# A change to a kernel

A Trainium2 kernel in raw Bass. Each change is traced through the code before it is run; then its result is given, and at the end why.

## The inputs

From the reference program:

~~~python
kernel_name = 'mk_prb_d1_jaxref_r8_8197c9'
_drawn_inputs = setup_inputs
def setup_inputs(seed: int=0):
    np.random.seed(seed)
    _w = jnp.asarray
    def _L0_attn_setup():
        import jax, jax.numpy as jnp
        import numpy as np
        D_MODEL = 256
        H = 16
        D_K = D_MODEL // H
        key = jax.random.key(seed)
        ks = jax.random.split(key, 9)
        b, n, d = (2, 256, D_MODEL)
        s = 1.0 / np.sqrt(d)
        return {'x': jax.random.normal(ks[0], (b, n, d), jnp.float32), 'Wq': jax.random.normal(ks[1], (d, d), jnp.float32) * s, 'bq': jax.random.normal(ks[2], (d,), jnp.float32) * 0.01, 'Wk': jax.random.normal(ks[3], (d, d), jnp.float32) * s, 'bk': jax.random.normal(ks[4], (d,), jnp.float32) * 0.01, 'Wv': jax.random.normal(ks[5], (d, d), jnp.float32) * s, 'bv': jax.random.normal(ks[6], (d,), jnp.float32) * 0.01, 'Wo': jax.random.normal(ks[7], (d, d), jnp.float32) * s, 'bo': jax.random.normal(ks[8], (d,), jnp.float32) * 0.01}
    _L0_attn_in = _L0_attn_setup()
    def _L0_ffn_setup():
        import jax, jax.numpy as jnp
        import numpy as np
        H = 256
        E = 16
        K = 4
        I = 176
        IS = 176 * 2
        B, S = (1, 128)
        key = jax.random.key(seed)
        ks = jax.random.split(key, 9)
        scale = 0.02
        return {'hidden_states': jax.random.normal(ks[0], (B, S, H), dtype=jnp.float32), 'gate_w': jax.random.normal(ks[1], (E, H), dtype=jnp.float32) * scale, 'w_gate': jax.random.normal(ks[2], (E, H, I), dtype=jnp.float32) * scale, 'w_up': jax.random.normal(ks[3], (E, H, I), dtype=jnp.float32) * scale, 'w_down': jax.random.normal(ks[4], (E, I, H), dtype=jnp.float32) * scale, 'sw_gate': jax.random.normal(ks[5], (H, IS), dtype=jnp.float32) * scale, 'sw_up': jax.random.normal(ks[6], (H, IS), dtype=jnp.float32) * scale, 'sw_down': jax.random.normal(ks[7], (IS, H), dtype=jnp.float32) * scale}
    _L0_ffn_in = _L0_ffn_setup()
    _d = {'L0_attn_x': _L0_attn_in['x'], 'L0_attn_Wq': _L0_attn_in['Wq'], 'L0_attn_bq': _L0_attn_in['bq'], 'L0_attn_Wk': _L0_attn_in['Wk'], 'L0_attn_bk': _L0_attn_in['bk'], 'L0_attn_Wv': _L0_attn_in['Wv'], 'L0_attn_bv': _L0_attn_in['bv'], 'L0_attn_Wo': _L0_attn_in['Wo'], 'L0_attn_bo': _L0_attn_in['bo'], 'L0_ffn_gate_w': _L0_ffn_in['gate_w'], 'L0_ffn_w_gate': _L0_ffn_in['w_gate'], 'L0_ffn_w_up': _L0_ffn_in['w_up'], 'L0_ffn_w_down': _L0_ffn_in['w_down'], 'L0_ffn_sw_gate': _L0_ffn_in['sw_gate'], 'L0_ffn_sw_up': _L0_ffn_in['sw_up'], 'L0_ffn_sw_down': _L0_ffn_in['sw_down']}
    _x0 = _d['L0_attn_x']
    _d['L0_attn_x'] = jax.random.normal(jax.random.fold_in(jax.random.key(seed), 1), (4, 1024, 256), dtype=_x0.dtype)
    del _x0
    return _d
def setup_inputs(seed=0):
    import zlib
    import numpy as np
    out = dict(_drawn_inputs(seed))
    spreads = {}
    factors = {'L0_attn_bq': 64.0,
     'L0_attn_bk': 64.0,
     'L0_attn_bv': 36.409,
     'L0_attn_bo': 39.848,
     'L0_ffn_gate_w': 8.0,
     'L0_ffn_w_gate': 8.0,
     'L0_ffn_w_up': 8.0,
     'L0_ffn_w_down': 7.998,
     'L0_ffn_sw_gate': 2.907,
     'L0_ffn_sw_up': 2.878,
     'L0_ffn_sw_down': 2.875,
     'L0_attn_Wq': 3.5,
     'L0_attn_Wk': 3.512,
     'L0_attn_Wv': 2.761}
    for name, (base, spread) in spreads.items():
        noise = np.random.default_rng([zlib.crc32(name.encode()), seed]).standard_normal(out[name].shape)
        drawn = base * np.exp(spread * noise) if base else spread * noise
        out[name] = jnp.asarray(drawn.astype(out[name].dtype))
    for name, factor in factors.items():
        out[name] = (out[name] * factor).astype(out[name].dtype)
    return out
~~~

## The kernel

This version passes the check below. Parts that the changes do not touch are left out, as marked.

~~~python
from contextlib import ExitStack
import concourse.bass as bass
from concourse import mybir
F32 = mybir.dt.float32
F16 = mybir.dt.float16
BF16 = mybir.dt.bfloat16
I32 = mybir.dt.int32
U32 = mybir.dt.uint32
ALU = mybir.AluOpType
ACT = mybir.ActivationFunctionType
AX = mybir.AxisListType
P = 128
XS = 64.0
WS = 256.0
HS = 8.0
PASSES = [(0, 0), (0, 1), (1, 0)]
# ... lines 17 to 23 left out
def token_mixer_with_experts(nc, x, wq, bq, wk, bk, wv, bv, wo, bo,
                             gate_w, w_gate, w_up, w_down, sw_gate, sw_up, sw_down, out):
    B, N, D = x.shape
    T = B * N
    E, _, I = w_gate.shape
    SH = sw_gate.shape[1] // I
    EW = E + SH
# ... lines 31 to 37 stand in the diff
    TPC = CH // P
    HG = H // 4
    NG = B * HG
    KT = N // P
    QC = N // CH
    UT = T * TOPK // P + E
    RS = UT * P
# ... lines 45 to 51 stand in the diff
    xcol_d = nc.dram_tensor("xcol_d", (TT, P, 4 * P), F16).ap()
    q_d = nc.dram_tensor("q_d", (B, HALVES, HG, 2, DK, 2, N), F16).ap()
    k_d = nc.dram_tensor("k_d", (B, HALVES, HG, 2, DK, 2, N), F16).ap()
    v_d = nc.dram_tensor("v_d", (B, HG, P, KT * VW), F32).ap()
    slot_d = nc.dram_tensor("slot_d", (RS, 2), I32).ap()
    acc_d = nc.dram_tensor("acc_d", (T + P, D), F32).ap()
    rsum_d = nc.dram_tensor("rsum_d", (2, 4, N), F32).ap()
    keep = ExitStack()
    with keep:
        def alloc(ctx):
            def sb(name, shape, dt=F32):
                return ctx.enter_context(nc.sbuf_tensor(name, shape, dt))
            def ps(name, shape, dt=F32):
                return ctx.enter_context(nc.psum_tensor(name, shape, dt))
            def sem(name):
                return ctx.enter_context(nc.semaphore(name))
            return sb, ps, sem
        sb, _, sem = alloc(keep)
        ident16 = sb("ident16", [P, P], F16)
# ... lines 71 to 77 stand in the diff
        logits = sb("logits", [P, TT, E])
        entry = sb("entry", [P, TT * TOPK, 2], I32)
        slot_i = sb("slot_i", [P, TT * TOPK], I32)
        tile_e = sb("tile_e", [1, UT], I32)
        Qs = sb("Qs", [P, NB, 2, N], F16)
        Ks = sb("Ks", [P, NB, 2, N], F16)
        Vs = sb("Vs", [P, NB, KT * VW + 2 * DK])
        qk_in = [sem(f"qk_in{i}") for i in range(NB)]
        v_in = [sem(f"v_in{i}") for i in range(NB)]
        s = Kernel()
        s.x, s.wq, s.bq, s.wk, s.bk, s.wv, s.bv, s.wo = x, wq, bq, wk, bk, wv, bv, wo
        s.bo, s.gate_w, s.w_gate, s.w_up, s.w_down, s.sw_gate, s.sw_up, s.sw_down = bo, gate_w, w_gate, w_up, w_down, sw_gate, sw_up, sw_down
        s.xf, s.out, s.xrow_d, s.xcol_d, s.q_d, s.k_d, s.v_d, s.slot_d = xf, out, xrow_d, xcol_d, q_d, k_d, v_d, slot_d
# ... lines 91 to 97 stand in the diff
        route(nc, s)
        attention_and_experts(nc, s)
class Kernel:
    pass
def wait_apart(eng, sem, value, passed):
    eng.wait_ge(sem, value)
    eng.sem_inc(passed, 1)
def load_keys_and_queries(sp, s, g):
    b, hg, buf = g // s.HG, g % s.HG, g % NB
    for e in range(2):
        for dst, src, blocks in ((s.Ks, s.k_d, ((0, 0), (1, 1), (2, 0))), (s.Qs, s.q_d, ((0, 0), (1, 0), (2, 1)))):
            for n, a in blocks:
                r = 64 * e + n * s.DK
                sp.dma_start(dst[r:r + s.DK, buf].rearrange("r j t -> r (j t)"),
                             src[b, a, hg, e].rearrange("r j t -> r (j t)")).then_inc(s.qk_in[buf], 16)
QK_LOADS = 12
def load_values(sp, s, g):
    b, hg, buf = g // s.HG, g % s.HG, g % NB
# ... lines 116 to 122 stand in the diff
    with ExitStack() as ctx:
        sb, ps, sem = s.alloc(ctx)
        w32 = sb("w32", [P, 3, HC, D])
        g32 = sb("g32", [E, D])
        w16 = sb("w16", [P, 3, 2, HC, D], F16)
        gT32 = sb("gT32", [P, HC, E])
        g16 = sb("g16", [P, 2, HC, E], F16)
# ... lines 130 to 136 stand in the diff
        XT = sb("XT", [P, 2, TPC, 2, HC, P], F16)
        st6 = sb("st6", [P, TPC, 6])
        mv = sb("mv", [P, TPC, 2])
# ... lines 140 to 145 left out
        F2 = sb("F2", [P, 4, HALVES, CH], F16)
        V = sb("V", [P, HG * TPC * 4, DK + 1])
        Vg = V[:, :, :].rearrange("p (g j h) e -> p g j h e", g=HG, j=TPC)
        tp = [ps(f"tp{i}", [P, 2, 4 * P], F16) for i in range(2)]
        qk = [ps(f"qk{i}", [P, CH]) for i in range(2)]
        vp = [ps(f"vp{i}", [P, 2, D]) for i in range(2)]
        lg = ps("lg", [P, TPC, E])
        gt = ps("gt", [P, HC, E])
        sp_passed = sem("sp_passed"); dve_passed = sem("dve_passed")
        const_set = sem("const_set"); const_made = sem("const_made"); wo_clear = sem("wo_clear"); wo_in = sem("wo_in")
        gu_in = [sem(f"gu_in{i}") for i in range(EPC)]; hi_made = sem("hi_made"); lo_made = sem("lo_made")
        w_in = sem("w_in"); w_scaled = sem("w_scaled"); b_in = sem("b_in"); w_hi = sem("w_hi"); w_lo = sem("w_lo"); v_ones = sem("v_ones"); k_ones = sem("k_ones"); half_made = sem("half_made"); b_scaled = sem("b_scaled")
        gt_done = sem("gt_done"); gt_out = sem("gt_out")
        x_in = [sem("x_in0"), sem("x_in1")]
        stats = sem("stats"); aggr = sem("aggr"); ve_done = sem("ve_done"); rv_done = sem("rv_done")
        rstd_done = sem("rstd_done"); nw_done = sem("nw_done"); xn_done = sem("xn_done"); xhi = sem("xhi"); xlo = sem("xlo")
        turned = sem("turned"); xt_done = sem("xt_done")
        qk_done = sem("qk_done"); f1_done = sem("f1_done"); f2_done = sem("f2_done"); v_done = sem("v_done"); v_out = sem("v_out")
        lg_done = sem("lg_done"); lg_out = sem("lg_out")
        xr_st = sem("xr_st"); xt_st = sem("xt_st"); qk_st = [sem(f"qk_st{i}") for i in range(4)]; v_st = sem("v_st")
# ... lines 166 to 179 left out
        def _(sp):
# ... lines 181 to 189 left out
            sp.dma_start(bvb[:, :], s.bv.rearrange("(a n) -> a n", a=1).broadcast_to([P, D])).then_inc(b_in, 16)
            sp.wait_ge(wo_clear, 1)
            for hg in range(HG):
                for h in range(4):
                    r = (4 * hg + h) * DK
                    sp.dma_start(s.woP[32 * h:32 * h + DK, hg, :], s.wo[r:r + DK, :]).then_inc(wo_in, 16)
            sp.dma_start(s.woP[DK:DK + 1, 0, :], s.bo.rearrange("(a n) -> a n", a=1)).then_inc(wo_in, 16)
# ... lines 197 to 200 left out
            def step(c, p, first, last):
# ... lines 202 to 204 left out
                for i in range(4):
# ... lines 206 to 208 left out
                    sp.dma_start(dst[bass.ds(b, 1), :, 2 * m:2 * m + 2, :, :, :, p * CH:(p + 1) * CH]
# ... lines 210 to 212 left out
                wait_apart(sp, v_out, 2 * HG * (c + 1), sp_passed)
                b = c // 2 if isinstance(c, int) else (c - p) // 2
                w = TPC * s.VW
                sp.dma_start(s.v_d[bass.ds(b, 1), :, :, p * w:(p + 1) * w].rearrange("o g p x -> p (o g) x"),
                             V[:, :, :].rearrange("p (g x) e -> p g (x e)", g=HG)).then_inc(v_st, 16)
            store_rows(0, 0)
            over_steps(sp, step)
            sp.wait_ge(wo_in, 16 * (4 * HG + 1))
            sp.wait_ge(xr_st, 16 * NCH)
            sp.wait_ge(xt_st, 16 * NCH)
            for i in range(4):
                sp.wait_ge(qk_st[i], 16 * NCH)
            sp.wait_ge(v_st, 16 * NCH)
        @block.gpsimd
        def _(pool):
            def load_x(p, src):
                pool.dma_start(X[:, p], src.rearrange("(j p) d -> p j d", p=P)).then_inc(x_in[p], 16)
# ... lines 230 to 243 stand in the diff
                last = pool.affine_select(out=t[:, :], in_=t[:, :], compare_op=ALU.not_equal, fill=1.0, base=0,
                                          pattern=[[-1, P]], channel_multiplier=1)
            last.then_inc(const_made, 1)
            for n in range(SH):
                c = slice(n * I, (n + 1) * I)
                load_expert(n, s.sw_gate[:, c], s.sw_up[:, c], s.sw_down[c, :])
            pool.memset(V[:, :, DK:DK + 1], 1.0).then_inc(v_ones, 1)
# ... lines 251 to 256 left out
            def halves(t, compare, fill, sign):
                for e in range(2):
                    part = t[64 * e:64 * e + 64]
                    pool.affine_select(out=part, in_=part, compare_op=compare, fill=fill, base=0,
# ... lines 261 to 267 left out
            pool.affine_select(out=s.keepk[:, :], in_=s.keepk[:, :], compare_op=ALU.is_ge, fill=0.0, base=0,
                               pattern=[[1, P]], channel_multiplier=-1).then_inc(const_made, 1)
            pool.wait_ge(const_made, 2)
            def step(c, p, first, last):
                if not last:
                    pool.wait_ge(xn_done, TPC * (c + 1))
# ... lines 274 to 280 stand in the diff
        def one(t):
            return t.rearrange("p o c n -> p (o c) n")
# ... lines 283 to 289 stand in the diff
                act.wait_ge(rv_done, c + 1)
                act.activation(rstd[:, :], rv[:, :], ACT.Sqrt, scale=XS * XS).then_inc(rstd_done, 1)
            def rows_high(c, p):
                for j in range(TPC):
# ... lines 294 to 296 left out
                    act.activation(XR[:, p, j, 0], XN[:, j], ACT.Copy).then_inc(xhi, 1)
            def columns(c, p):
                for j in range(TPC):
                    if j % 2 == 0:
                        act.wait_ge(turned, TPC * c + j + 2)
                    if j == 0 and not (isinstance(c, int) and c < 2):
                        act.wait_ge(xt_st, 16 * (c - 1))
                        act.wait_ge(v_done, 2 * (c - 1))
# ... lines 305 to 313 stand in the diff
                act.wait_ge(qk_done, 4 * c + i + 1)
                if i >= 2 or not (isinstance(c, int) and c == 0):
                    act.wait_ge(f2_done, 4 * c + i - 1)
                bias = bqk[:, i // 2, i % MO:i % MO + 1]
                act.activation(F[:, i % 2], qk[i % 2][:, :], ACT.Identity, scale=QS / (XS * WS), bias=bias)
                if not (isinstance(c, int) and c == 0):
                    act.wait_ge(qk_st[i], 16 * c)
                act.activation(F2[:, i, 0], qk[i % 2][:, :], ACT.Identity, scale=QS / (XS * WS),
                               bias=bias).then_inc(f1_done, 1)
            def step(c, p, first, last):
# ... lines 324 to 331 left out
                if more(p, last):
                    columns(c + 1, 1 - p)
                act.wait_ge(lg_done, c + 1)
                act.activation(s.logits[:, bass.ds(c * TPC, TPC), :], lg[:, :, :], ACT.Copy,
                               scale=1.0 / (XS * WS)).then_inc(lg_out, 1)
# ... lines 337 to 339 left out
            for i in range(2):
                for h in range(HC):
                    to = F[:, i, h * D:(h + 1) * D].rearrange("p (g e r j) -> p e g r j", g=HG, e=2, j=2)
                    of = w32[:, i, h].rearrange("p (g j e r) -> p e g r j", g=HG, e=2, j=2)
                    for e in range(2):
                        act.activation(to[:, e], of[:, e], ACT.Copy, scale=WS).then_inc(w_scaled, 1)
            for i in range(2):
                act.wait_ge(w_scaled, 2 * HC * (i + 1))
                act.activation(flat(w16[:, i, 0]), F[:, i], ACT.Copy).then_inc(w_hi, 1)
            act.activation(w16[:, 2, 0], w32[:, 2], ACT.Copy, scale=WS).then_inc(w_hi, 1)
            act.wait_ge(gt_out, 1)
            act.activation(g16[:, 0], gT32[:, :, :], ACT.Copy, scale=WS).then_inc(w_hi, 1)
# ... lines 352 to 358 left out
        def _(dve):
# ... lines 360 to 375 left out
            def normalise(c, p):
# ... lines 377 to 379 left out
                newton(c, 2, dve.tensor_scalar(nw[:, 2], nw[:, 1], -0.5 / (XS * XS), 1.5, ALU.mult, ALU.add))
                newton(c, 3, dve.tensor_tensor(rfin[:, :], rstd[:, :], nw[:, 2], ALU.mult))
                if not (isinstance(c, int) and c == 0):
                    dve.wait_ge(xlo, TPC * c)
                for j in range(TPC):
                    dve.tensor_scalar(XN[:, j], X[:, p, j], mv[:, j, 0:1], rfin[:, j:j + 1],
                                      ALU.subtract, ALU.mult).then_inc(xn_done, 1)
            def rows_low(c, p):
                for j in range(TPC):
                    dve.wait_ge(xhi, TPC * c + j + 1)
                    dve.tensor_tensor(XR[:, p, j, 1], XN[:, j], XR[:, p, j, 0], ALU.subtract).then_inc(xlo, 1)
            def low_half(c, i):
                dve.wait_ge(f1_done, 4 * c + i + 1)
                dve.tensor_tensor(F2[:, i, 1], F[:, i % 2], F2[:, i, 0], ALU.subtract).then_inc(f2_done, 1)
            def values(c, i):
# ... lines 395 to 397 left out
                for g in range(HG):
                    gc = slice(4 * g * DK, 4 * (g + 1) * DK)
                    dve.scalar_tensor_tensor(
                        out=Vg[:, g, 2 * i:2 * i + 2, :, 0:DK],
                        in0=vp[i][:, :, gc].rearrange("p j (h e) -> p j h e", h=4), scalar=1.0 / (XS * WS),
# ... lines 403 to 415 stand in the diff
                    variances(c + 1, 1 - p)
                low_half(c, 0)
                low_half(c, 1)
# ... lines 419 to 431 left out
            for i in range(2):
                dve.wait_ge(w_hi, i + 1)
                dve.tensor_tensor(flat(w16[:, i, 1]), F[:, i], flat(w16[:, i, 0]), ALU.subtract).then_inc(w_lo, 1)
            dve.wait_ge(w_hi, 3)
            dve.scalar_tensor_tensor(out=w16[:, 2, 1], in0=w32[:, 2], scalar=WS, in1=w16[:, 2, 0],
                                     op0=ALU.mult, op1=ALU.subtract).then_inc(w_lo, 1)
            dve.wait_ge(w_hi, 4)
            dve.scalar_tensor_tensor(out=g16[:, 1], in0=gT32[:, :, :], scalar=WS, in1=g16[:, 0],
                                     op0=ALU.mult, op1=ALU.subtract).then_inc(w_lo, 1)
            dve.wait_ge(b_in, 16 * (2 * HG + 2))
            dve.tensor_scalar(bqk[:, :, :], bqk[:, :, :], QS, None, ALU.mult).then_inc(b_scaled, 1)
# ... lines 443 to 448 left out
        def _(pe):
            def turn(c, p):
# ... lines 451 to 460 left out
            def step(c, p, first, last):
# ... lines 462 to 484 left out
                for i in range(2):
                    if began:
                        pe.wait_ge(v_out, 2 * HG * c)
# ... lines 488 to 495 left out
            pe.wait_ge(b_in, 16 * (2 * HG + 2))
# ... lines 497 to 503 left out
def route(nc, s):
    TT, E, TOPK, UT, RS = s.TT, s.E, s.TOPK, s.UT, s.RS
    with ExitStack() as ctx:
        sb, ps, sem = s.alloc(ctx)
# ... lines 508 to 550 left out
        const = sem("r_const"); step = sem("r_step"); expd = sem("r_exp"); mm = sem("r_mm")
        routed = sem("routed"); zeroed = sem("zeroed"); c0 = sem("r_c0")
# ... lines 553 to 556 left out
        def _(pool):
# ... lines 558 to 566 left out
            pool.iota(s.entry[:, :, 0], [[P, TT], [0, TOPK]], base=0, channel_multiplier=1).then_inc(c0, 1)
            pool.wait_ge(c0, 3)
            pool.dma_start(s.xrow_d[s.T:s.T + P, :], zrow[:, :]).then_inc(zeroed, 16)
# ... lines 570 to 575 left out
        def _(sp):
# ... lines 577 to 580 left out
        def _(act):
# ... lines 582 to 584 left out
        def _(pe):
# ... lines 586 to 594 left out
        def _(dve):
            done = [0]
            def then(ins):
                done[0] += 1
                ins.then_inc(step, 1)
                dve.wait_ge(step, done[0])
# ... lines 601 to 641 left out
            then(dve.tensor_tensor(base[:, :], tend[:, :], tiles_f[:, :], ALU.subtract))
            then(dve.tensor_scalar(base[:, :], base[:, :], float(P), None, ALU.mult))
# ... lines 644 to 646 left out
            then(dve.tensor_tensor(pk[:, :, :, :], place[:, :, :].rearrange("p (a t) e -> p a t e", a=1)
                                   .broadcast_to([P, TOPK, TT, E]), hot[:, :, :, :], ALU.mult))
# ... lines 649 to 653 left out
            then(dve.tensor_scalar(pt_f[:, :], pf, float(UT), None, ALU.mult))
            then(dve.scalar_tensor_tensor(out=slot_f[:, :], in0=hi_f[:, :], scalar=1.0 - P * UT, in1=pt_f[:, :],
                                          op0=ALU.mult, op1=ALU.add))
            then(dve.tensor_copy(s.slot_i[:, :], slot_f[:, :]))
            dve.wait_ge(mm, 5)
            dve.tensor_copy(s.tile_e[:, :], te_p[:, :, :].rearrange("p c t -> p (c t)")[:, 0:UT]).then_inc(routed, 1)
# ... lines 660 to 666 stand in the diff
        sb, ps, sem = s.alloc(ctx)
        PB = 3
        probs = sb("probs", [P, PB, 4 * CH])
        part = sb("part", [P, 2, 2, 2, 2, KT])
        rmax = sb("rmax", [P, 2, 4 * KT])
        nm = sb("nm", [4 * KT, 2, 2, P], F16)
        oe = sb("oe", [P, QC, CH])
        sums = sb("sums", [P, 4 * N // P])
        recs = sb("recs", [P, 4 * N // P])
        rb = sb("rb", [P, QC, CH])
        OT = sb("OT", [P, HG, N])
        YA = sb("YA", [P, KT, D])
        slots = sb("slots", [P, UT, 2], I32)
        GB, AHEAD = 8, 10
        XG = sb("XG", [P, GB, 2, HC, P], F16)
        XC = sb("XC", [P, 2, 2, HC, P], F16)
        xs = sb("xs", [P, 2, D])
# ... lines 684 to 691 stand in the diff
        smp = ps("smp", [P, 2, CH])
        stp = ps("stp", [P, 2, CH])
        pvp = ps("pvp", [P, CH])
        gup = ps("gup", [P, CH])
        turn = ps("turn", [P, CH])
# ... lines 697 to 703 stand in the diff
        last_tiles = [stp[:, 0, 0:D], stp[:, 1, 0:D], gup[:, 0:D], turn[:, 0:D]]
        SLOTS = 20
        ST = TT - KT
        SU = ST * SH
        NV = TT * SH + UT
# ... lines 709 to 721 left out
        STEPS = [(q, t, max(0, t * P - q * CH)) for q in range(QC) for t in range((q + 1) * CH // P)]
        NST = len(STEPS)
        DIAG = [st for st, (q, t, _) in enumerate(STEPS) if t * P >= q * CH]
        SCP = []
        for st, (_, _, q0) in enumerate(STEPS):
            SCP += [(st, (0, 1))] if CH - q0 <= CH // 2 else [(st, (0,)), (st, (1,))]
        assert len(SCP) == SLOTS and MP == TURN
        LAST = [max(n for n, x in enumerate(SCP) if x[0] == st) for st in range(NST)]
# ... lines 730 to 741 left out
        def fixed_work(g, n):
            st, pairs = SCP[n]
# ... lines 744 to 768 left out
        def half_after(b, h):
            last = (b + 1) * HG * SLOTS + PROJECT_FROM + h * KT + KT - 2
            return max(v - 1 - SU for v in range(SU + 1, SU + UT + 1) if second_slot[v] <= last)
        HALF_AFTER = {half_after(b, h): (b, h) for b in range(B - 1) for h in range(2)}
        assert len(HALF_AFTER) == 2 * (B - 1)
        assert second_slot[NV - KT // 2 * SH] < (NG - 1) * SLOTS + LAST_FROM
# ... lines 775 to 779 left out
        ALL_ADDS = (1 + UT // 2 + len(HALF_AFTER), UT // 2)
        a_const = sem("a_const")
        smax_done = sem("smax_done"); red_done = sem("red_done"); rmax_done = sem("rmax_done")
        mT_done = sem("mT_done"); nm_a = sem("nm_a"); nm_done = sem("nm_done"); nm_in = sem("nm_in")
        st_done = sem("st_done"); exp_done = sem("exp_done"); pv_done = sem("pv_done"); oe_done = sem("oe_done")
        sums_in = sem("sums_in"); rec_done = sem("rec_done"); rec_st = sem("rec_st"); rb_in = sem("rb_in")
        ot_done = sem("ot_done"); wo_done = sem("wo_done"); ya_done = sem("ya_done")
        scattered = sem("scattered"); sl_in = sem("sl_in")
        xg_in = [sem(f"xg_in{i}") for i in range(GB)]
        xc_in = [sem("xc_in0"), sem("xc_in1")]; xs_in = [sem("xs_in0"), sem("xs_in1")]
# ... lines 790 to 796 stand in the diff
        @block.gpsimd
        def _(pool):
# ... lines 799 to 804 stand in the diff
            pool.dma_start(s.out[T:T + P, :], YA[:, 0]).then_inc(added[0], 16)
            for i in range(TT * TOPK):
                pool.indirect_dma_start(s.slot_d, bass.IndirectOffsetOnAxis(ap=s.slot_i[:, i:i + 1], axis=0),
                                        s.entry[:, i, :], None).then_inc(scattered, 16)
            pool.wait_ge(scattered, 16 * TT * TOPK)
# ... lines 810 to 812 left out
            def gather(r):
# ... lines 814 to 816 left out
                pool.indirect_dma_start(XG[:, q].rearrange("p a c t -> p (a c t)"), None, s.xrow_d,
                                        bass.IndirectOffsetOnAxis(ap=slots[:, r, 0:1], axis=0)).then_inc(xg_in[q], 16)
            def scatter_add(r):
# ... lines 820 to 822 left out
                pool.indirect_dma_start((s.out, s.acc_d)[r % 2], bass.IndirectOffsetOnAxis(ap=slots[:, r, 0:1], axis=0),
# ... lines 824 to 856 left out
        def _(sp):
# ... lines 858 to 870 left out
            def spread_reciprocals(g):
# ... lines 872 to 874 left out
                for h in range(4):
                    sp.dma_start(rb[32 * h:32 * h + 32].rearrange("p q c -> p (q c)"),
                                 s.rsum_d[g % 2, h:h + 1, :].broadcast_to([32, N])).then_inc(rb_in, 16)
            def shared_columns(t):
                if t >= 2:
                    sp.wait_ge(gu_done, SH * (t - 1))
                sp.dma_start(XC[:, t % 2].rearrange("p a c t -> p (a c t)"), s.xcol_d[t]).then_inc(xc_in[t % 2], 16)
            def late_columns(t):
                sp.wait_ge(xp_done, UT - GB + t - ST + 1)
# ... lines 884 to 903 left out
            sp.wait_ge(a_const, 2)
            sp.dma_start(s.acc_d.rearrange("(t p) d -> p t d", p=P),
                         YA[:, 0:1].broadcast_to([P, TT + 1, D])).then_inc(cleared, 16)
            sp.dma_start(s.out[ST * P:T, :], s.xf[ST * P:T, :]).then_inc(cleared, 16)
# ... lines 908 to 935 left out
        def _(pe):
            def masks(banks, col, mask, halves):
                for a, begin, end in halves:
                    for e in range(2):
                        rows = slice(64 * e, 64 * e + 64)
# ... lines 941 to 943 left out
            def max_piece(g, m, banks, reduced):
# ... lines 945 to 952 left out
                for i, (t, k0, w, col) in enumerate(blocks):
                    for e in range(2):
                        rows = slice(64 * e, 64 * e + STK)
# ... lines 956 to 962 left out
            def turn_max(g):
                pe.wait_ge(rmax_done, g + 1)
                pe.transpose(mxp, rmax[:, g % 2, :], s.ident[:, :]).then_inc(mT_done, 1)
            def score_piece(g, n):
                st, pairs = SCP[n]
# ... lines 968 to 974 left out
                for i, j in enumerate(pairs):
                    for e in range(2):
                        rows = slice(64 * e, 64 * e + STM)
# ... lines 978 to 981 left out
            def values(g, st):
# ... lines 983 to 989 left out
                if st in DIAG:
                    pe.wait_ge(masked, len(DIAG) * g + DIAG.index(st) + 1)
                else:
                    pe.wait_ge(exp_done, SLOTS * g + LAST[st] + 1)
                for h in range(4):
                    o = t * VW + h * (DK + 1)
                    last = pe.matmul(pvp[32 * h:32 * h + 32, q0:CH], Vs[:, buf, o:o + 2 * DK],
                                     probs[:, st % PB, h * w:(h + 1) * w], start=t == 0,
                                     stop=t == (q + 1) * CH // P - 1, tile_position=(0, 32 * h))
                last.then_inc(pv_done, 1)
            def project_groups(bank, t, begin, end):
                for hg in range(begin, end):
                    last = pe.matmul(bank, OT[:, hg, t * P:(t + 1) * P], s.woP[:, hg, :],
                                     start=hg == 0, stop=hg == HG - 1)
                return last
            def project(b, t, youts):
                if t == 0:
                    pe.wait_ge(ot_done, QC * HG * (b + 1) - (1 if b == B - 1 else 0))
# ... lines 1008 to 1011 left out
                project_groups(wop if b < B - 1 else early, t, 0, HG).then_inc(wo_done, 1)
            def spread_sums(q):
                pe.wait_ge(inverted, q + 1)
                if q == 0:
                    pe.wait_ge(nm_done, NG)
                    pe.wait_ge(sel_made, 1)
# ... lines 1018 to 1027 stand in the diff
                q = r % GB
                pe.wait_ge(xg_in[q], 16 * (r // GB + 1))
                pe.wait_ge(hl_done, turned_h[0])
                if turned_rows[0]:
                    pe.wait_ge(xc_done, turned_rows[0])
                for a in range(2):
                    for h in range(HC):
                        o = (a * HC + h) * P
# ... lines 1036 to 1040 left out
            def expert_of(v):
                return experts[v - SU] if shared_of(v) is None else E + v % SH
            def gate_up(v):
                if v:
                    pe.wait_ge(hf_done, v)
                u = shared_of(v)
                if u is not None:
                    x = u // SH
                    if u % SH == 0:
# ... lines 1050 to 1053 left out
                    columns = XC[:, x % 2] if x < ST else XG[:, x - ST]
                else:
                    x = v - SU
                    pe.wait_ge(xc_done, x + 1)
                    columns = XC[:, x % 2]
                e = expert_of(v)
# ... lines 1060 to 1066 stand in the diff
            def turn_h(v):
                pe.wait_ge(hf_done, v + 1)
                if v:
                    pe.wait_ge(hl_done, v)
# ... lines 1071 to 1093 stand in the diff
            for m in range(MP):
                max_piece(0, m, (smp, stp)[m % 2], m - 1)
            turn_max(0)
# ... lines 1097 to 1099 left out
            for g in range(NG):
                for n in range(SLOTS):
# ... lines 1102 to 1107 left out
                    if a is not None and z is not None:
# ... lines 1109 to 1140 left out
            for i in range(KT // 2):
                project_groups(last_tiles[i], KT // 2 + i, HG - 1, HG).then_inc(wo_done, 1)
        @block.vector
        def _(dve):
# ... lines 1145 to 1150 left out
            def close_max(g):
                p = g % 2
                dve.wait_ge(red_done, MP * (g + 1))
                dve.tensor_tensor(rmax[:, p, :], part[:, p, 0].rearrange("p e j t -> p (e j t)"),
                                  part[:, p, 1].rearrange("p e j t -> p (e j t)"), ALU.max).then_inc(rmax_done, 1)
            def send_to_rows(g):
                p = g % 2
                dve.wait_ge(mT_done, g + 1)
                dve.tensor_scalar(nm[:, p, 0], mxp, -1.0 / ONES, None, ALU.mult).then_inc(nm_a, 1)
                dve.wait_ge(nm_a, g + 1)
                dve.scalar_tensor_tensor(out=nm[:, p, 1], in0=mxp, scalar=-1.0 / ONES, in1=nm[:, p, 0], op0=ALU.mult,
                                         op1=ALU.subtract).then_inc(nm_done, 1)
# ... lines 1163 to 1172 left out
            def normalise(g):
                b, hg = g // HG, g % HG
# ... lines 1175 to 1177 left out
                for q in range(QC):
                    dve.tensor_tensor(OT[:, hg, q * CH:(q + 1) * CH], rb[:, q], oe[:, q], ALU.mult).then_inc(ot_done, 1)
# ... lines 1180 to 1185 left out
            def normalise_last(q):
                dve.wait_ge(spread, q + 1)
                dve.wait_ge(oe_done, QC * (NG - 1) + q + 1)
                dve.tensor_tensor(OT[:, HG - 1, q * CH:(q + 1) * CH], smp[:, q, :], oe[:, q], ALU.mult).then_inc(ot_done, 1)
            def silu_times_up(v):
                dve.wait_ge(th_done, v + 1)
                dve.scalar_tensor_tensor(out=sg[:, :], in0=th[:, :], scalar=1.0, in1=gup[:, 0:I],
                                         op0=ALU.add, op1=ALU.mult).then_inc(sg_done, 1)
# ... lines 1194 to 1200 stand in the diff
                dve.tensor_tensor(h16[:, v % 2, 1].rearrange("i c t -> i (c t)"), hp,
                                  h16[:, v % 2, 0].rearrange("i c t -> i (c t)"), ALU.subtract).then_inc(hl_done, 1)
            def shared_out(t):
                if t >= ST:
                    dve.wait_ge(y_done, SH * (t + 1) + UT)
                    if (t - ST) % (KT // 2) == 0:
                        dve.wait_ge(added[0], 16 * (adds_before_half(B - 2, (t - ST) // (KT // 2)) + 1))
                    dve.tensor_scalar(YA[:, t - ST], yp, 1.0 / (HS * WS), None, ALU.mult).then_inc(yo_done, 1)
                    return
                dve.wait_ge(y_done, SH * (t + 1))
# ... lines 1211 to 1213 left out
                dve.scalar_tensor_tensor(out=Y[:, t % YB], in0=yp, scalar=1.0 / (HS * WS), in1=xs[:, t % 2],
                                         op0=ALU.mult, op1=ALU.add).then_inc(yo_done, 1)
# ... lines 1216 to 1224 left out
            def with_shared(t, bank):
                dve.wait_ge(yo_done, ST + UT + t + 1)
                dve.tensor_tensor(YA[:, t], bank, YA[:, t], ALU.add).then_inc(ya_done, 1)
            def mask_probs(g, st):
                w = CH - STEPS[st][2]
                block = probs[:, st % PB, 0:4 * w].rearrange("p (h w) -> p h w", h=4)[:, :, 0:P]
                dve.wait_ge(exp_done, SLOTS * g + LAST[st] + 1)
                dve.tensor_tensor(block, block, s.keepk[:, :].rearrange("p (h k) -> p h k", h=1).broadcast_to([P, 4, P]),
                                  ALU.min).then_inc(masked, 1)
            def after_second(v):
# ... lines 1235 to 1241 stand in the diff
            send_to_rows(0)
            for g in range(NG):
                for n in range(SLOTS):
                    a, z = FIRST.get((g, n)), SECOND.get((g, n))
                    if a is not None and z is not None:
# ... lines 1247 to 1250 left out
                        if n == TURN - 1:
                            close_max(g + 1)
                    if n == TURN and g + 1 < NG:
# ... lines 1254 to 1267 stand in the diff
                        normalise(g - 1)
                    if n == OUT0:
                        if g == NG - 1:
# ... lines 1271 to 1284 left out
        def _(act):
            def exps(g, n):
                st, pairs = SCP[n]
                w = CH - STEPS[st][2]
                act.wait_ge(st_done, SLOTS * g + n + 1)
                if n != LAST[st] or len(pairs) == 2:
                    if NST * g + st >= PB:
                        act.wait_ge(pv_done, NST * g + st - PB + 1)
                if len(pairs) == 2:
                    to = probs[:, st % PB, 0:4 * w].rearrange("p (j e w) -> p e j w", j=2, e=2)
                    of = stp[:, :, 0:2 * w].rearrange("p e (j w) -> p e j w", j=2)
                else:
                    j = pairs[0]
                    to = probs[:, st % PB, 2 * j * w:(2 * j + 2) * w].rearrange("p (e w) -> p e w", e=2)
                    of = stp[:, :, 0:w]
                act.activation(to, of, ACT.Exp, scale=float(DK) ** -0.5 / QS ** 2).then_inc(exp_done, 1)
            def gates(v):
                act.wait_ge(gu_done, v + 1)
                if v:
                    act.wait_ge(sg_done, v)
                act.activation(th[:, :], gup[:, 0:I], ACT.Tanh, scale=0.5 / (XS * WS)).then_inc(th_done, 1)
            def high_part(v):
                act.wait_ge(hT_done, v + 1)
# ... lines 1308 to 1313 stand in the diff
                act.activation(XC[:, r % 2].rearrange("p a c t -> p (a c t)"), xp, ACT.Copy).then_inc(xc_done, 1)
            def second_half(v):
                high_part(v)
                if v and shared_of(v - 1) is None:
                    routed_out(v - 1 - SU)
            def routed_out(r):
# ... lines 1320 to 1327 left out
                act.activation(Y[:, r % YB], yp, ACT.Copy, scale=weight).then_inc(yo_done, 1)
            for g in range(NG):
                for n in range(SLOTS):
                    a, z = FIRST.get((g, n)), SECOND.get((g, n))
                    if a is not None and z is not None:
                        second_half(z)
                    exps(g, n)
                    if a is not None:
                        if SU <= a + 1 < SU + UT:
                            columns(a + 1 - SU)
                        gates(a)
                    elif z is not None:
                        second_half(z)
_INS = ["L0_attn_x", "L0_attn_Wq", "L0_attn_bq", "L0_attn_Wk", "L0_attn_bk", "L0_attn_Wv", "L0_attn_bv",
        "L0_attn_Wo", "L0_attn_bo", "L0_ffn_gate_w", "L0_ffn_w_gate", "L0_ffn_w_up", "L0_ffn_w_down",
        "L0_ffn_sw_gate", "L0_ffn_sw_up", "L0_ffn_sw_down"]
def kernel(**inputs):
    import numpy as _np
    import concourse.bacc as _bacc
# ... lines 1347 to 1360 left out
~~~

## The check

Each version is built for the chip and then run in the instruction-level simulator with its race detector on. The run must end, and the outputs must be finite and agree with the reference within bounds. A version can fail by a data race, a semaphore race, a deadlock, NaN or inf, wrong values, a read of memory that it has not written, or a refusal by the build. The simulator fills memory that was never written with NaN and refuses most reads of bytes that still belong to an earlier tile.

## Change 1, to the kernel above

~~~diff
--- before.py
+++ after.py
@@ -31,7 +31,7 @@
     H, DK = 16, D // 16
     TOPK = 4
     HC = D // P
-    IP = I // 2
+    IT = I - P
     TT = T // P
     CH = 512
     NCH = T // CH
@@ -45,7 +45,7 @@
     STK = TERMS * DK
     STM = STK + 2
     VW = 4 * (DK + 1)
-    assert D == 256 and N % CH == 0 and I % 2 == 0 and DK == 16
+    assert D == 256 and N % CH == 0 and 0 < IT <= 48 and DK == 16
     nc.disable_value_cache = True
     xf = x.rearrange("b n d -> (b n) d")
     xrow_d = nc.dram_tensor("xrow_d", (T + P, 2 * D), F16).ap()
@@ -71,7 +71,7 @@
         idh = sb("idh", [P, 2, P], BF16)
         ident = sb("ident", [P, P])
         gu_w = sb("gu_w", [P, EW, 2, HC, 2 * I], F16)
-        dn_w = sb("dn_w", [IP, EW, 2, 2, D], F16)
+        dn_w = sb("dn_w", [P, EW, 3, D], F16)
         woP = sb("woP", [P, HG, D])
         maskq = sb("maskq", [P, 2, P], BF16)
         keepk = sb("keepk", [P, P])
@@ -91,7 +91,7 @@
         s.rsum_d, s.alloc, s.ident16, s.idh, s.ident, s.gu_w, s.dn_w, s.woP = rsum_d, alloc, ident16, idh, ident, gu_w, dn_w, woP
         s.maskq, s.keepk, s.logits, s.entry, s.slot_i, s.tile_e, s.B, s.N = maskq, keepk, logits, entry, slot_i, tile_e, B, N
         s.D, s.T, s.E, s.I, s.SH, s.EW, s.H, s.DK = D, T, E, I, SH, EW, H, DK
-        s.TOPK, s.HC, s.IP, s.TT, s.CH, s.NCH, s.TPC, s.HG = TOPK, HC, IP, TT, CH, NCH, TPC, HG
+        s.TOPK, s.HC, s.IT, s.TT, s.CH, s.NCH, s.TPC, s.HG = TOPK, HC, IT, TT, CH, NCH, TPC, HG
         s.NG, s.KT, s.QC, s.UT, s.RS, s.STK, s.STM = NG, KT, QC, UT, RS, STK, STM
         s.VW, s.Qs, s.Ks, s.Vs, s.qk_in, s.v_in, s.acc_d = VW, Qs, Ks, Vs, qk_in, v_in, acc_d
         prepare(nc, s)
@@ -116,7 +116,7 @@
     sp.dma_start(s.Vs[:, buf, 0:s.KT * s.VW], s.v_d[b, hg]).then_inc(s.v_in[buf], 16)
 def prepare(nc, s):
     D, E, HC, H, DK, TT, TPC, CH, NCH = s.D, s.E, s.HC, s.H, s.DK, s.TT, s.TPC, s.CH, s.NCH
-    I, IP, HG, SH = s.I, s.IP, s.HG, s.SH
+    I, IT, HG, SH = s.I, s.IT, s.HG, s.SH
     MO = D // P
     EPC = E // NCH
     assert EPC == SH == 2 and NCH % 2 == 0 and NCH >= 6 and s.QC == 2 and s.HG == 2 * MO
@@ -130,7 +130,7 @@
         bqk = sb("bqk", [P, 2, MO])
         bvb = sb("bvb", [P, D])
         gu = sb("gu_stage", [P, EPC, HC, 2, I])
-        dn = sb("dn_stage", [IP, EPC, 2, D])
+        dn = sb("dn_stage", [P, EPC, 2, D])
         X = sb("X", [P, 2, TPC, D])
         XN = sb("XN", [P, TPC, D])
         XR = sb("XR", [P, 2, TPC, 2, D], F16)
@@ -230,14 +230,17 @@
             def load_expert(n, g, u, d):
                 pool.dma_start(gu[:, n, :, 0, :], g.rearrange("(c p) i -> p c i", p=P)).then_inc(gu_in[n], 16)
                 pool.dma_start(gu[:, n, :, 1, :], u.rearrange("(c p) i -> p c i", p=P)).then_inc(gu_in[n], 16)
-                pool.dma_start(dn[:, n], d.rearrange("(c p) n -> p c n", p=IP)).then_inc(gu_in[n], 16)
+                pool.dma_start(dn[:, n, 0], d[0:P, :]).then_inc(gu_in[n], 16)
+                for r in (0, P // 2):
+                    pool.dma_start(dn[r:r + IT, n, 1], d[P:I, :]).then_inc(gu_in[n], 16)
             for p in range(2):
                 load_x(p, s.xf[p * CH:(p + 1) * CH, :])
             for t in (s.ident16, s.ident):
                 pool.memset(t[:, :], 0.0)
             for t in (s.idh, s.maskq):
                 pool.memset(t[:, :, :], 0.0)
-            last = pool.memset(s.keepk[:, :], 3.0e38)
+            pool.memset(s.keepk[:, :], 3.0e38)
+            last = pool.memset(dn[:, :, 1], 0.0)
             last.then_inc(const_set, 1)
             pool.wait_ge(const_set, 1)
             for t in (s.ident16, s.ident):
@@ -274,7 +277,7 @@
                     load_x(p, s.xf[bass.ds((c + 2) * CH, CH), :])
                 for n in range(EPC):
                     e = c * EPC + n
-                    pool.wait_ge(lo_made, 2 * (c * EPC + n + 1))
+                    pool.wait_ge(lo_made, 3 * (c * EPC + n + 1))
                     load_expert(n, *(w[bass.ds(e, 1)].rearrange("o r c -> (o r) c") for w in (s.w_gate, s.w_up, s.w_down)))
             over_steps(pool, step)
             pool.wait_ge(k_ones, 1)
@@ -283,7 +286,7 @@
         def expert_parts(c, n):
             e = slice(E + n, E + n + 1) if c is None else bass.ds(c * EPC + n, 1)
             return ([one(s.gu_w[:, e, a]).rearrange("p c (a i) -> p c a i", a=2) for a in range(2)],
-                    [one(s.dn_w[:, e, a]) for a in range(2)])
+                    [one(s.dn_w[:, e, 0:3:2])] + [one(s.dn_w[:, e, a:a + 1]) for a in range(3)])
         @block.scalar
         def _(act):
             def root(c):
@@ -305,9 +308,9 @@
                     act.activation(XT[:, p, j].rearrange("p a c t -> p (a c t)"), tp[j // 2][:, j % 2],
                                    ACT.Copy).then_inc(xt_done, 1)
             def weights_high(c, n):
-                (gh, _), (dh, _) = expert_parts(c, n)
+                (gh, _), (dh, *_) = expert_parts(c, n)
                 done = 0 if c is None else c + 1
-                act.wait_ge(gu_in[n], 48 * (done + 1))
+                act.wait_ge(gu_in[n], 80 * (done + 1))
                 act.activation(gh, gu[:, n], ACT.Copy, scale=WS).then_inc(hi_made, 1)
                 act.activation(dh, dn[:, n], ACT.Copy, scale=WS).then_inc(hi_made, 1)
             def product(c, i):
@@ -403,13 +406,16 @@
                         in1=bvb[:, gc].rearrange("p (j h e) -> p j h e", j=1, h=4).broadcast_to([P, 2, 4, DK]),
                         op0=ALU.mult, op1=ALU.add).then_inc(v_out, 1)
             def weights_low(c, n):
-                (gh, gl), (dh, dl) = expert_parts(c, n)
+                (gh, gl), (_, dh, dl, tl) = expert_parts(c, n)
                 done = n if c is None else SH + c * EPC + n
                 dve.wait_ge(hi_made, 2 * done + 1)
                 dve.scalar_tensor_tensor(out=gl, in0=gu[:, n], scalar=WS, in1=gh,
                                          op0=ALU.mult, op1=ALU.subtract).then_inc(lo_made, 1)
                 dve.wait_ge(hi_made, 2 * done + 2)
-                dve.scalar_tensor_tensor(out=dl, in0=dn[:, n], scalar=WS, in1=dh,
+                dve.scalar_tensor_tensor(out=dl, in0=dn[:, n, 0:1], scalar=WS, in1=dh,
+                                         op0=ALU.mult, op1=ALU.subtract).then_inc(lo_made, 1)
+                dve.scalar_tensor_tensor(out=tl[P // 2:P // 2 + IT], in0=dn[P // 2:P // 2 + IT, n, 1:2], scalar=WS,
+                                         in1=tl[P // 2:P // 2 + IT],
                                          op0=ALU.mult, op1=ALU.subtract).then_inc(lo_made, 1)
             def step(c, p, first, last):
                 if more(p, last):
@@ -660,7 +666,7 @@
 def attention_and_experts(nc, s):
     D, N, B, H, DK, HG, NG, KT, QC, CH, TT = s.D, s.N, s.B, s.H, s.DK, s.HG, s.NG, s.KT, s.QC, s.CH, s.TT
     STK, STM, VW = s.STK, s.STM, s.VW
-    E, SH, I, IP, HC, UT, TOPK, T = s.E, s.SH, s.I, s.IP, s.HC, s.UT, s.TOPK, s.T
+    E, SH, I, IT, HC, UT, TOPK, T = s.E, s.SH, s.I, s.IT, s.HC, s.UT, s.TOPK, s.T
     Qs, Ks, Vs, qk_in, v_in = s.Qs, s.Ks, s.Vs, s.qk_in, s.v_in
     assert N == 2 * CH and HG == 4 and QC == 2
     with ExitStack() as ctx:
@@ -684,8 +690,8 @@
         th = sb("th", [P, I])
         sg = sb("sg", [P, I])
         FB = 3
-        hf = sb("hf", [P, FB, I])
-        h16 = sb("h16", [IP, 2, 2, 2, P], F16)
+        hf = sb("hf", [P, FB, 2 * P])
+        h16 = sb("h16", [P, 2, 2, 2, P], F16)
         sel = sb("sel", [P, P])
         YB = 4
         Y = sb("Y", [P, YB, D])
@@ -697,7 +703,7 @@
         outs = ps("outs", [P, 2, D])
         mxp = smp[0:4 * KT, 0, 0:P]
         xp = turn[:, 0:2 * P].bitcast(F16)
-        hp = turn[0:IP, 2 * P:4 * P]
+        hp = turn[:, 2 * P:4 * P]
         yp = outs[:, 0]
         wop = outs[:, 1]
         early = smp[:, 1, 0:D]
@@ -790,7 +796,7 @@
         sel_made = sem("sel_made"); floored = sem("floored"); inverted = sem("inverted"); spread = sem("spread")
         late_in = [sem(f"late_in{i}") for i in range(GB)]
         xp_done = sem("xp_done"); xc_done = sem("xc_done"); gu_done = sem("gu_done"); th_done = sem("th_done")
-        sg_done = sem("sg_done"); hf_done = sem("hf_done"); hT_done = sem("hT_done"); hh_done = sem("hh_done"); hl_done = sem("hl_done")
+        sg_done = sem("sg_done"); hf_done = sem("hf_done"); hT_done = sem("hT_done"); hh_done = sem("hh_done"); hl_done = sem("hl_done"); hd_done = sem("hd_done")
         y_done = sem("y_done"); yo_done = sem("yo_done"); added = [sem("added0"), sem("added1")]; merged = sem("merged"); cleared = sem("cleared"); masked = sem("masked")
         out_st = [sem(f"out_st{i}") for i in range(YB)]
         block = ctx.enter_context(nc.Block())
@@ -799,6 +805,7 @@
             pool.memset(part[:, :, 1], -3.0e38).then_inc(a_const, 1)
             pool.memset(YA[:, 0], 0.0).then_inc(a_const, 1)
             pool.memset(sel[:, :], 0.0).then_inc(a_const, 1)
+            pool.memset(hf[:, :, I:], 0.0).then_inc(a_const, 1)
             pool.wait_ge(a_const, 3)
             pool.affine_select(out=sel[:, :], in_=sel[:, :], compare_op=ALU.not_equal, fill=1.0, base=-DK,
                                pattern=[[-32, 4], [0, 32]], channel_multiplier=1).then_inc(sel_made, 1)
@@ -1018,10 +1025,11 @@
                 else:
                     pe.wait_ge(ya_done, TT - KT // 2)
                 pe.matmul(smp[:, q, :], sel[:, :], rb[:, q], start=True, stop=True).then_inc(spread, 1)
-            def weights_of(t, e, *ix):
+            def weights_of(t, e, rows, *ix):
                 if isinstance(e, int):
-                    return t[(slice(None), e) + ix]
-                return t[(slice(None), bass.ds(e, 1)) + ix].rearrange("p o i -> p (o i)")
+                    return t[(slice(0, rows), e) + ix]
+                return t[(slice(0, rows), bass.ds(e, 1)) + ix].rearrange("p o i -> p (o i)")
+            DOWN = ((0, 0, P, 0), (0, 0, P, 1), (1, 0, P, 0), (0, 1, P // 2 + IT, 2), (1, 1, IT, 2))
             experts = {}
             turned_rows, turned_h = [0], [0]
             def turn_rows(r):
@@ -1060,7 +1068,7 @@
                 n = 0
                 for a, b in PASSES:
                     for h in range(HC):
-                        last = pe.matmul(gup[:, 0:2 * I], columns[:, a, h], weights_of(s.gu_w, e, b, h, slice(0, 2 * I)),
+                        last = pe.matmul(gup[:, 0:2 * I], columns[:, a, h], weights_of(s.gu_w, e, P, b, h, slice(0, 2 * I)),
                                          start=n == 0, stop=n == 5)
                         n += 1
                 last.then_inc(gu_done, 1)
@@ -1071,23 +1079,23 @@
                 if turned_rows[0]:
                     pe.wait_ge(xc_done, turned_rows[0])
                 for c in range(2):
-                    last = pe.transpose(hp[:, c * P:(c + 1) * P], hf[:, v % FB, c * IP:(c + 1) * IP], s.ident[:, :])
+                    last = pe.transpose(hp[:, c * P:(c + 1) * P], hf[:, v % FB, c * P:(c + 1) * P], s.ident[:, :])
                 last.then_inc(hT_done, 1)
                 turned_h[0] += 1
             def down(v, projected):
                 begin, end = (True, True) if shared_of(v) is None else (v % SH == 0, v % SH == SH - 1)
                 pe.wait_ge(hl_done, v + 1)
+                pe.wait_ge(hd_done, v + 1)
                 if begin and v:
                     pe.wait_ge(yo_done, outs_before(v))
                 if projected:
                     pe.wait_ge(ya_done, projected)
                 e = expert_of(v)
                 n = 0
-                for c in range(2):
-                    for a, b in PASSES:
-                        last = pe.matmul(yp, h16[:, v % 2, a, c], weights_of(s.dn_w, e, b, c, slice(0, D)),
-                                         start=begin and n == 0, stop=end and n == 5)
-                        n += 1
+                for a, c, rows, part in DOWN:
+                    last = pe.matmul(yp, h16[0:rows, v % 2, a, c], weights_of(s.dn_w, e, rows, part, slice(0, D)),
+                                     start=begin and n == 0, stop=end and n == len(DOWN) - 1)
+                    n += 1
                 last.then_inc(y_done, 1)
                 if shared_of(v) is None:
                     del experts[v - SU]
@@ -1194,7 +1202,7 @@
                 dve.wait_ge(sg_done, v + 1)
                 if v >= FB:
                     dve.wait_ge(hT_done, v - FB + 1)
-                dve.scalar_tensor_tensor(out=hf[:, v % FB], in0=sg[:, :], scalar=0.5 * HS / (XS * WS) ** 2,
+                dve.scalar_tensor_tensor(out=hf[:, v % FB, 0:I], in0=sg[:, :], scalar=0.5 * HS / (XS * WS) ** 2,
                                          in1=gup[:, I:2 * I], op0=ALU.mult, op1=ALU.mult).then_inc(hf_done, 1)
             def low_part(v):
                 dve.wait_ge(hh_done, v + 1)
@@ -1235,7 +1243,7 @@
                 u = shared_of(v - 1) if v else None
                 if u is not None and u % SH == SH - 1:
                     shared_out(u // SH)
-            dve.wait_ge(a_const, 1)
+            dve.wait_ge(a_const, 4)
             for m in range(MP):
                 reduce_piece(0, m, (smp, stp)[m % 2])
             close_max(0)
@@ -1254,14 +1262,14 @@
                         send_to_rows(g + 1)
                     if project_at(g, n) is not None:
                         attention_out(*project_at(g, n))
+                    for st in DIAG:
+                        if LAST[st] == n:
+                            mask_probs(g, st)
                     if a is not None:
                         silu_times_up(a)
                     elif z is not None:
                         low_part(z)
                         after_second(z)
-                    for st in DIAG:
-                        if LAST[st] == n:
-                            mask_probs(g, st)
                     if n == RECIPS and g:
                         reciprocals(g - 1)
                     if n == FINISH and g:
@@ -1308,6 +1316,8 @@
                 if v >= 2:
                     act.wait_ge(y_done, v - 1)
                 act.activation(h16[:, v % 2, 0].rearrange("i c t -> i (c t)"), hp, ACT.Copy).then_inc(hh_done, 1)
+                act.wait_ge(hh_done, v + 1)
+                act.activation(h16[P // 2:P // 2 + IT, v % 2, 0, 1], h16[0:IT, v % 2, 0, 1], ACT.Copy).then_inc(hd_done, 1)
             def columns(r):
                 act.wait_ge(xp_done, r + 1)
                 act.wait_ge(gu_done, SU + r - 1)
~~~

### Trace

1. The hunks in order.
   - Constants: `IP` becomes `IT = I - P` (176 − 128 = 48), and the assert becomes `0 < IT <= 48`.
   - `dn_w` goes from [88, EW, 2, 2, D] to [128, EW, 3, D], and `dn_stage` becomes [128, EPC, 2, D].
   - `load_expert` issues three down DMAs instead of one; the zero memset of `dn[:, :, 1]` now carries `const_set`.
   - `lo_made` counts 3 per expert, and the `gu_in` wait goes from 48 to 80.
   - `expert_parts` and `weights_low` are rewritten for parts 0, 1 and 2.
   - `hf` widens to 2·P columns, `h16` to 128 partitions and `hp` to 128 partitions of `turn`.
   - `hd_done` is new. `a_const` gets a fourth increment, and DVE waits for 4.
   - `weights_of` takes `rows`, and `DOWN` lists five matmuls.
   - `mask_probs` moves ahead of `silu_times_up` and `low_part`.
   - `high_part` gains an ACT copy to partitions 64 to 111 of `h16`.

2. Space. With T = 4096, E = 16 and SH = 2, EW is 18. `dn_w` per partition goes from 18·4·256·2 = 36864 B to 18·3·256·2 = 27648 B. `hf` grows by 3·80·4 = 960 B. `dn_stage` and `h16` keep their bytes per partition. The sum shrinks.

3. Is the padding of `dn` written before ACT reads `dn[:, n]`? The memset zeroes all 128 partitions of block 1, and `pool.wait_ge(const_set, 1)` precedes the first printed `load_expert` call. The DMAs then fill rows 0 to 47 and 64 to 111 of block 1 and all of block 0. Later experts rewrite the same rows, so 48 to 63 and 112 to 127 stay zero. Each load posts 2 + 1 + 2 = 5 DMAs, 80 counts, matching `80 * (done + 1)`, where `done` is 0 for the shared expert and c + 1 afterwards. Closed.

4. `weights_high` writes `dn_w[:, e, 0:3:2]`, parts 0 and 2, from blocks 0 and 1; shapes are [128, 2, 256] on both sides. `weights_low` writes part 1 from block 0 and part 0, then rewrites part 2 rows 64 to 111 as WS·dn − high in place, after `hi_made >= 2 * done + 2`. Output and inputs all start at partition 64, in one quadrant, and each element is read at the address it is written to. Part 2 ends as high tail in 0 to 47, zero in 48 to 63, low tail in 64 to 111.

5. Staging reuse: expert n = 0 of c = 0 waits `lo_made >= 3`, the three increments of shared expert 0. At n = 1 it is 6. At c = 7, n = 1 it is 48, with 16 prior experts done. ACT's reads precede these through `hi_made`. The counts agree.

6. Are the `hf` pad columns 176 to 255 written before PE transposes them? The pool memset is the fourth `a_const` increment, DVE waits for 4 before any work, and PE's `turn_h` waits `hf_done` from DVE. The other waits, `pool.wait_ge(a_const, 3)` and `sp.wait_ge(a_const, 2)`, cover earlier memsets of the same FIFO queue, so the added one leaves their order alone. `hp` is `turn[:, 256:512]` in columns and `xp` occupies columns 0 to 255, as before.

7. Does `DOWN` give the three-pass product? (0,0,128,0), (0,0,128,1) and (1,0,128,0) cover the first 128 rows. (0,1,112,2) multiplies the high tail by the high weights on rows 0 to 47, and its copy by the low weights on rows 64 to 111, with zeros between. (1,1,48,2) takes the low tail by the high weights. `stop` falls at n == 4. Values come out right if `h16` holds what is intended.

8. Could moving `mask_probs` block? It waits `exp_done >= SLOTS*g + LAST[st] + 1` at n == LAST[st]. ACT runs `exps(g, n)` before `gates(a)`; when both a and z exist, `second_half(z)` precedes it, fed by turns of earlier work. In the z-only slot `exps` also precedes `second_half(z)`. ACT does not need the later DVE `silu_times_up(a)` to reach that exponential. No cycle appears in the printed lines; PE's order in the slot is left out.

9. The new ACT copy and its neighbours. ACT: `act.activation(h16[:, v % 2, 0]..., hp, ACT.Copy).then_inc(hh_done, 1)`, then `act.wait_ge(hh_done, v + 1)`, then a copy writing `h16[64:112, v % 2, 0, 1]`, with `hd_done`. Same-engine ordering is covered by the wait. PE's `down` waits `hd_done >= v + 1`, so the matmul sees the copy. Who else touches those bytes?

10. DVE `low_part(v)`: `dve.wait_ge(hh_done, v + 1)`, followed directly by `dve.tensor_tensor(h16[:, v % 2, 1]..., hp, h16[:, v % 2, 0]..., ALU.subtract)`. `h16` now has 128 partitions and the slice takes all of them, both c blocks. So it reads partitions 64 to 111 of `h16[:, v % 2, 0, 1]`, the very 48 partitions × 128 F16 values ACT rewrites. Does anything order the two? For v = 0, `hh_done` reaches 1 and releases DVE and ACT together. DVE never waits on `hd_done`; ACT waits on no `hl_done` before the copy. Only PE waits on `hd_done`, and its `y_done` comes after both, so it orders nothing between them. The Trainium skill's architecture overview says the engines run in parallel and synchronise only through semaphores. The same holds at v = 1 and at the last v, with buffer v % 2. This stays open: a read and a write of the same SBUF bytes, unordered.

11. Does the clash alter values? The affected results are rows 64 to 111 of the low part's c = 1. `DOWN` reads the low c = 1 only on rows 0 to 47. Either order gives finite, unused numbers, so wrong values or NaN would not follow; the race detector is what meets it.

12. Reuse across v: ACT's writes for v + 2 wait `y_done >= v + 1`, after PE waited both `hl_done` and `hd_done` of v. That closes later overlaps.

13. Weighing: staging, counts, padding and arithmetic all close. The one fault is the ACT duplicate against the DVE whole-tile read, present on every schedule from v = 0. The forecast is a data race on `h16`.

Verdict before the run: it fails with a data race (chance of passing: 5 in 100).

### Result

The version failed with a data race.

~~~text
RaceCondition: Single-core race (core 0)
WRITE(h16) without proper synchronization with prior op READ(h16) which is DVE instruction #482, but this WRITE is only synchronized with DVE instructions through #476.
Prior Instruction I-28997 : DVE TensorTensor wait:S[hh_done]>=1 out=[dt.float16@h16_set+256:[[1024, 128], [1, 256]]] in=[dt.float32@turn_set+256:[[512, 128], [1, 256]], dt.float16@h16_set:[[1024, 128], [1, 256]]] op=AluOpType.subtract  update:S[hl_done]++1
Current Instruction I-31819 : ACT Activation wait:S[hh_done]>=1 out=[dt.float16@h16_set+65664:[[1024, 48], [1, 128]]] in=[dt.float16@h16_set+128:[[1024, 48], [1, 128]], 0, 1, 0] func=ActivationFunctionType.Copy  update:S[hd_done]++1
~~~

## Trying a fix

Step 10 found it: DVE's `hh_done` wait precedes the READ(h16) across 128 partitions, and ACT's WRITE at +65664 is partition 64, element 128, synchronised only through DVE #476, not #482. Repair: keep `low_part` off the 48 duplicated rows, which adds no wait between the engines.

~~~diff
--- before.py
+++ after.py
@@ -1207,6 +1207,7 @@
             def low_part(v):
                 dve.wait_ge(hh_done, v + 1)
-                dve.tensor_tensor(h16[:, v % 2, 1].rearrange("i c t -> i (c t)"), hp,
-                                  h16[:, v % 2, 0].rearrange("i c t -> i (c t)"), ALU.subtract).then_inc(hl_done, 1)
+                dve.tensor_tensor(h16[:, v % 2, 1, 0], hp[:, 0:P], h16[:, v % 2, 0, 0], ALU.subtract)
+                dve.tensor_tensor(h16[0:IT, v % 2, 1, 1], hp[0:IT, P:2 * P], h16[0:IT, v % 2, 0, 1],
+                                  ALU.subtract).then_inc(hl_done, 1)
             def shared_out(t):
                 if t >= ST:
~~~

The second block's subtraction now touches partitions 0 to 47 and ACT writes 64 to 111, so no byte is shared. `DOWN` reads the low second block with 48 rows only, so nothing unwritten is read. `hl_done` still rises once per v, on the later instruction of one in-order engine. No wait or space is added. What remains is a hidden second fault, in the reordered `mask_probs` or the left-out slot lines. Chance of passing: 88 in 100.

The patched version passed the check.

The run confirms that no access pair in the patched version trips the detector and that the values hold without the low part's rows 48 to 127 in the second block; the patched version was not run on a chip. The patch cures the fault: the bytes are disjoint and no wait is added. It gives up one whole-tile subtract for two smaller ones. No other printed place needs mending.

## Why change 1 failed

Engines run in parallel and are ordered only by semaphores, as the Trainium skill's architecture overview says. A shared wait on one increment orders each waiter after the producer, not the waiters among themselves. Before the change nothing wrote that half again after `hh_done` until the buffer was reused, so the whole-tile read was safe.

On a chip (not run) the race could alter only rows 64 to 111 of the low c = 1 block. `DOWN` reads that block with `rows` = `IT` = 48, so by the code only the checker objects.

The trace in hindsight. The forecast before the first run was right, and step 10 decided it. Steps 3, 5 and 7 hold as well. Recounted: 5 DMAs give 80; `lo_made` reaches 48 at c = 7, n = 1; five `DOWN` entries stop at n == 4.

Step 8 leaned on PE lines that are left out. The patched version keeps the moved `mask_probs` and passes, so no deadlock arises there in the simulator. Step 11's view that values stay right under the race is from the code; the patched version, which leaves low rows 48 to 127 of the second block unwritten, agrees that they are unused.

To carry over. When a copy is added that rewrites part of a tile after its completion semaphore has been raised, check every access of the rewritten bytes by another engine, a read or a write, and first those released by that same semaphore. Each needs a wait that orders it before or after the copy, or, in SBUF, bytes apart from it. The race detector asks this even when the values so read are never used.
